# A change to a kernel

A Trainium2 kernel in raw Bass. Each change is traced through the code before it is run; then its result is given, and at the end why.

## The inputs

From the reference program:

~~~python
kernel_name = 'mk_flamingo_gated_d2_seqx_r8_fbb3c4'
~~~

The reference program's inputs, by name, type and shape:

~~~text
x: float32 [16, 128, 256]
ctx_2048: float32 [16, 128, 256]
g_xattn: float32 [2]
g_ffn: float32 [2]
L0_ffn_W_syn: float32 [1024, 256]
L0_ffn_b_syn: float32 [1024]
L0_ffn_W_out: float32 [256, 1024]
L0_ffn_b_out: float32 [256]
L0_ffn_gamma: float32 [256]
L0_ffn_beta: float32 [256]
L1_xattn_ssm_kernel: float32 [16, 256]
L1_xattn_D: float32 [16]
L1_ffn_gate_w: float32 [64, 256]
L1_ffn_w_gate_up: float32 [64, 352, 256]
L1_ffn_w_down: float32 [64, 256, 176]
L1_ffn_ws_gate_up: float32 [704, 256]
L1_ffn_ws_down: float32 [256, 352]
~~~

## The kernel

This version passes the check below. Parts that the changes do not touch are left out, as marked.

~~~python
import concourse.bass as bass
from concourse import mybir
from contextlib import ExitStack
def build(nc, x, ctxn, ctxT, ctxH, toep, gates_in, wsynT, woutT, bsyn, bout, gamma, beta, ssm_D,
          gateT, wexp, wd1, wsgu, wsd, out):
    f32, bf16, i32, u32 = mybir.dt.float32, mybir.dt.bfloat16, mybir.dt.int32, mybir.dt.uint32
    ALU = mybir.AluOpType
    ACT = mybir.ActivationFunctionType
    AX = mybir.AxisListType
    P = 128
    NT = 16
    D = 256
# ... lines 13 to 24 left out
    T = NT * P
    E = 64
    K = 6
    F = 176
    F1 = F - P
    GU = 368
    CAP = 256
    ROW = 272
    CT, CE, CW = D, D + 1, D + 1 + K
    FS = [(0, P), (P, P), (2 * P, 96)]
    FSH = 352
    MAXB = 96
    NPAIR = NT // 2
    xs_rows = nc.dram_tensor("xs_rows", (E * T + P, ROW), f32, kind="Internal").ap()
    rows_v = xs_rows[0:E * T, :].rearrange("(e c) d -> e c d", c=T)
    acc = [nc.dram_tensor(f"acc{i}", (T + 2 * P, D), f32, kind="Internal").ap() for i in range(2)]
    with ExitStack() as ctx:
        def sb(name, shape, dt=f32):
            return ctx.enter_context(nc.sbuf_tensor(name, shape, dt))
        def sem(name):
            return ctx.enter_context(nc.semaphore(name))
        X = sb("X", [P, NT, D])
        Z = sb("Z", [P, NT * N])
# ... lines 48 to 51 left out
        H2 = sb("H2", [P, NT, D])
# ... lines 53 to 62 left out
        ctx_s = sb("ctx_s", [P, 2, D])
# ... lines 64 to 67 left out
        hs = sb("hs", [P, 2, D])
        hTs = sb("hTs", [P, 2, 2, P])
        bsyn_b = sb("bsyn_b", [P, N])
        bout_b = sb("bout_b", [P, D])
        gam_b = sb("gam_b", [P, D])
        bet_b = sb("bet_b", [P, D])
        D_b = sb("D_b", [P, NH])
        ident = sb("ident", [P, P])
# ... lines 76 to 99 left out
        up = sb("up", [P, NT], u32); dn = sb("dn", [P, NT], u32)
# ... lines 101 to 106 left out
        bad_i = sb("bad_i", [P, 1], i32)
        H = Z[:, 0:NT * ROW].rearrange("p (t d) -> p t d", t=NT)
        back = [b.rearrange("p (t d) -> p t d", t=NT) for b in (qT[:, :, :, :].rearrange("p l b i -> p (l b i)"), Z[:, 0:NT * D])]
# ... lines 110 to 112 left out
        sil0 = H2f[:, 3072:3584].rearrange("p (a t) -> p a t", a=2)
        sil1 = H2f[0:F1, 3584:4096].rearrange("p (a t) -> p a t", a=2)
        qTf = qT[:, :, :, :].rearrange("p l b i -> p (l b i)")
        hid0 = qTf[:, 0:512].rearrange("p (a t) -> p a t", a=2)
        hid1 = qTf[:, 512:1024].rearrange("p (a t) -> p a t", a=2)
        xs_sb = Z[:, 8448:8448 + 8 * ROW].rearrange("p (a b d) -> p a b d", a=4, b=2)
        w_sb = Z[:, 10624:10624 + 4 * (2 * GU + D)].rearrange("p (a f) -> p a f", a=4)
        xT = qTf[:, 2176:2176 + 1024].rearrange("p (a k t) -> p a k t", a=2, k=2)
        wtf = wt[:, :, :].rearrange("p a n -> p (a n)")
        wsgu_sb = wtf[:, 0:2 * 2 * FSH].rearrange("p (k f) -> p k f", k=2)
        wgu_sb = w_sb[:, :, 0:2 * GU].rearrange("p a (k f) -> p a k f", k=2)
        wd0_sb = w_sb[:, :, 2 * GU:2 * GU + D]
        wd1_sb = wtf[:, 1408:1408 + 4 * D].rearrange("p (a d) -> p a d", a=4)
        hidf = hidden[:, :, :].rearrange("p a n -> p (a n)")
        oh = hidf[:, 0:4 * K * E].rearrange("p (a q k e) -> p a q k e", a=2, q=2, k=K)
        hidTf = hidT[:, :, :].rearrange("p a n -> p (a n)")
        prod = hidTf[:, 0:2 * K * E].rearrange("p (q k e) -> p q k e", q=2, k=K)
        y_sb = hidTf.rearrange("p (a b d) -> p a b d", a=4, b=2)
        hst = hidTf[:, 1024:1024 + 4 * D].rearrange("p (a q d) -> p a q d", a=2, q=2)
        fill = sb("fill", [P, 2, ROW])
        wsd_sb = sb("wsd_sb", [P, 3, D])
# ... lines 134 to 148 left out
        e6 = sb("e6", [P, 2, 2, K])
# ... lines 150 to 154 left out
        slotf = sb("slotf", [P, 2, K])
        slot = sb("slot", [P, NT, K], i32)
        wsel = sb("wsel", [P, 4, 2, K])
        wtok = sb("wtok", [P, 8, 2])
        toki = sb("toki", [P, 8, 2], i32)
        cnt_f = sb("cnt_f", [E, P])
        nb_i = sb("nb_i", [E, P], i32)
        nb_j = sb("nb_j", [E, P], i32)
        nb_b = sb("nb_b", [E, P], bf16)
        ov_s = sb("ov_s", [P, 12])
        ov_w = sb("ov_w", [P, 3, E])
        ov_c = sb("ov_c", [P, 2, E])
        bvals = sb("bvals", [P, 3, P])
        rows_f = sb("rows_f", [P, 3, P])
        gidx = sb("gidx", [P, P], i32)
        gvalid = sb("gvalid", [P, P])
# ... lines 171 to 177 stand in the diff
        pT, pA, pC, pY = banks[0:2], banks[2:4], banks[4:6], banks[6:8]
        r_turn, r_log = banks[0], [banks[1], banks[7]]
        s_up, s_y = banks[2:5], banks[5:7]
        junk = qT[:, :, :, :].rearrange("p l b i -> p (l b i)").bitcast(bf16).rearrange("p (t n) -> p t n", n=N)
        ajunk = hh[:, :, :].rearrange("p a n -> p (a n)").bitcast(bf16).rearrange("p (t n) -> p t n", n=N)
        x_in = [sem(f"x_in{c}") for c in range(4)]
        small_in = sem("small_in")
        wraw_in = sem("wraw_in")
        consts = sem("consts")
        w_ready = sem("w_ready")
        wabs_ready = sem("wabs_ready")
# ... lines 189 to 262 left out
        guA_done = sem("guA_done")
        guC_done = sem("guC_done")
        silA_done = sem("silA_done")
        silC_done = sem("silC_done")
        y_done = sem("y_done")
        y_ready = sem("y_ready")
        tok_ready = sem("tok_ready")
        nb_ready = sem("nb_ready")
        ov_done = sem("ov_done")
        bval_ready = sem("bval_ready")
        brow_done = sem("brow_done")
# ... lines 274 to 283 stand in the diff
        o_silu = sem("o_silu")
        o_hid = sem("o_hid")
        o_y = sem("o_y")
        o_yr = sem("o_yr")
# ... lines 288 to 294 stand in the diff
        xs_in = [sem(f"xs_in{s}") for s in range(4)]
        ctx_in = [sem("ctx_in0"), sem("ctx_in1")]
        head_in = [sem("head_in0"), sem("head_in1")]
        tick = {n: sem("tick_" + n) for n in ("pool", "dve", "sp", "pe", "act")}
        def alone(eng, name):
            eng.sem_inc(tick[name], 1)
        def there(t):
            return type(t) is not int or 0 <= t < NT
        def later(t):
            return type(t) is not int or t >= 2
        EARLY, LATE = 6, NT - 2
# ... lines 306 to 317 left out
        def _(sp):
# ... lines 319 to 331 left out
            with sp.Fori(1, NT // 2) as i:
                for par in range(2):
# ... lines 334 to 336 left out
                    alone(sp, "sp")
# ... lines 338 to 343 left out
            with sp.Fori(1, NH // 2) as i:
                for par in range(2):
# ... lines 346 to 348 left out
                    alone(sp, "sp")
# ... lines 350 to 355 left out
            def load_weights(e, s, done):
                sp.dma_start(w_sb[:, s, :], wexp[e]).then_inc(done, 16)
                sp.dma_start(wd1_sb[0:F1, s, :], wd1[e]).then_inc(done, 16)
            def load_rows(e, s):
                sp.dma_start(xs_sb[:, s].rearrange("p b d -> p (b d)"),
                             rows_v[e, 0:CAP, :].rearrange("(p b) d -> p (b d)", b=2)).then_inc(xs_in[s], 16)
            sp.wait_ge(o3_ready, 2 * NH)
            sp.wait_ge(wd1_zero, 1)
            for s in range(4):
                load_weights(s, s, w_in[s])
            sp.wait_ge(scattered, 16 * NT * K)
            for s in range(4):
                load_rows(s, s)
            with sp.Fori(1, E // 4) as i:
                for s in range(4):
                    e = 4 * i + s
                    sp.wait_ge(tok_ready, e - 3)
                    sp.wait_ge(y_done, e - 3)
# ... lines 374 to 392 stand in the diff
                             acc[0][c * 4 * P:(c + 1) * 4 * P, :].rearrange("(t p) d -> p t d", p=P)).then_inc(back_in[c], 16)
            for c in range(4):
                if c < 3:
                    sp.wait_ge(sum_done, c + 1)
                else:
                    sp.wait_ge(sum3_step, 2)
                sp.dma_start(out[4 * c:4 * c + 4].rearrange("t p d -> p t d"), X[:, 4 * c:4 * c + 4, :]).then_inc(out_done, 16)
            sp.wait_ge(out_done, 64)
        @block.gpsimd
        def _(pool):
            pool.memset(ident[:, :], 0.0)
# ... lines 404 to 408 left out
            pool.affine_select(out=ident[:, :], in_=ident[:, :], compare_op=ALU.not_equal, fill=1.0,
# ... lines 410 to 419 left out
            pool.memset(fill[:, :, :], 0.0).then_inc(p_step, 1)
            pool.wait_ge(p_step, 2)
            pool.affine_select(out=tri[:, :], in_=tri[:, :], compare_op=ALU.is_gt, fill=0.0,
                               base=0, pattern=[[1, P]], channel_multiplier=-1)
            pool.affine_select(out=trii[:, :], in_=trii[:, :], compare_op=ALU.is_ge, fill=0.0,
                               base=0, pattern=[[1, E]], channel_multiplier=-1)
            for t_, base, pat, cm in ((iota_e, 0, [[1, E]], 0), (iota_row, 0, [[T, E]], 0), (pid, 0, [[0, 1]], 1),
                                      (dump, E * T, [[0, 1]], 1)):
                pool.iota(t_[:, :], pattern=pat, base=base, channel_multiplier=cm, allow_small_or_imprecise_dtypes=True)
            pow_input(0)
            def pow_tile(t, ready, done):
                pool.wait_ge(ready, t + 1)
                alone(pool, "pool")
                pool.tensor_tensor(rstd[:, bass.ds(t, 1)], mv[:, t, 1:2], neghalf[:, 0:1], ALU.pow).then_inc(done, 1)
# ... lines 434 to 443 left out
            for a_ in acc:
                for c in range(T // P // 8):
                    pool.dma_start(a_[8 * c * P:8 * (c + 1) * P, :].rearrange("(p r) d -> p r d", r=8),
                                   fill[:, 0:1, 0:D].to_broadcast([P, 8, D])).then_inc(zeroed, 16)
                pool.dma_start(a_[T:T + 2 * P, :].rearrange("(p r) d -> p r d", r=2),
                               fill[:, 0:1, 0:D].to_broadcast([P, 2, D])).then_inc(zeroed, 16)
            pool.wait_ge(zeroed, 16 * 6)
            pool.iota(fill[:, :, CT:CT + 1], pattern=[[P, 2], [0, 1]], base=T, channel_multiplier=1,
                      allow_small_or_imprecise_dtypes=True).then_inc(c_done, 1)
            pool.wait_ge(c_done, 1)
            with pool.Fori(0, E) as i:
                pool.dma_start(rows_v[i, 0:CAP, :].rearrange("(p b) d -> p (b d)", b=2),
                               fill[:, :, :].rearrange("p b d -> p (b d)")).then_inc(filled, 16)
# ... lines 457 to 479 left out
            pool.memset(wd1_sb[:, :, :], 0.0).then_inc(wd1_zero, 1)
            pool.iota(H[:, :, CT:CT + 1], pattern=[[P, NT], [0, 1]], base=0, channel_multiplier=1, allow_small_or_imprecise_dtypes=True)
            pool.memset(H[:, :, CW + K:ROW], 0.0).then_inc(c_done, 1)
            pool.wait_ge(prod_done, NH)
            pool.memset(hid1[:, :, :], 0.0).then_inc(hid1_zero, 1)
# ... lines 485 to 487 left out
            pool.wait_ge(filled, 16 * E)
            for i in range(NPAIR // 2):
                for par in range(2):
                    u = 2 * i + par
                    pool.wait_ge(slots_ready, u + 1)
                    for q in range(2):
                        for k in range(K):
                            pool.indirect_dma_start(
                                out=xs_rows[:, :],
                                out_offset=bass.IndirectOffsetOnAxis(ap=slot[:, 2 * u + q, k:k + 1], axis=0),
# ... lines 498 to 509 stand in the diff
                alone(pool, "pool")
                if not (first and g < 2):
                    pool.wait_ge(added[s % 2], 32 * turn)
                    alone(pool, "pool")
                for j in range(2):
                    pool.indirect_dma_start(
                        out=acc[s % 2][:, :], out_offset=bass.IndirectOffsetOnAxis(ap=toki[:, g, j:j + 1], axis=0),
                        in_=y_sb[:, s, j, :], in_offset=None, compute_op=ALU.add).then_inc(added[s % 2], 16)
            for g in range(8):
                add_rows(0, g, True)
# ... lines 520 to 540 stand in the diff
            pool.tensor_tensor(X[:, 12:16, :], X[:, 12:16, :], back[0][:, 12:16, :], ALU.add).then_inc(sum3_step, 1)
        @block.tensor
        def _(pe):
            pe.wait_ge(consts, 1)
            def scores(b, par):
                pe.wait_ge(ctx_in[par], 16 * (b - par) + 32)
                pe.wait_ge(qn_ready, b + 1)
                if later(b):
                    pe.wait_ge(attn_ready, b - 1)
                for e in range(2):
                    m = pe.matmul(psum[:, par, e * D:(e + 1) * D], ctx_s[:, par, e * P:(e + 1) * P], qn[:, par, :],
                                  start=True, stop=True)
                m.then_inc(sc_done, 1)
            def mix(b, par):
# ... lines 555 to 558 left out
                for e in range(2):
                    m = pe.matmul(psum[:, 2, 0:D], vTs[:, par, e, :], attn[:, par, e, :], start=(e == 0), stop=(e == 1))
                m.then_inc(pv_done, 1)
            def turn(b, par):
# ... lines 563 to 565 left out
                for k in range(2):
                    m = pe.transpose(psum[:, 3, k * P:(k + 1) * P], hs[:, par, k * P:(k + 1) * P], ident[:, :])
# ... lines 568 to 594 left out
            def turn_hidden(b, par):
# ... lines 596 to 598 left out
                for c in range(8):
                    m = pe.transpose(psum[:, 2 + 2 * par + c // 4, (c % 4) * P:(c % 4 + 1) * P],
                                     hidden[:, par, c * P:(c + 1) * P], ident[:, :])
                m.then_inc(hidT_full, 1)
            def project(b, par):
# ... lines 604 to 606 left out
                for c in range(8):
                    m = pe.matmul(psum[:, par, 0:D], hidT[:, par, c * P:(c + 1) * P], wout[:, c, :], start=(c == 0), stop=(c == 7))
                m.then_inc(o_done, 1)
            def turn_q(b, par):
# ... lines 611 to 613 left out
                for k in range(2):
                    m = pe.transpose(psum[:, 6 + par, k * P:(k + 1) * P], hs[:, par, k * P:(k + 1) * P], ident[:, :])
# ... lines 616 to 637 left out
            def sum_queries(h, par):
                pe.wait_ge(halves_ready, h + 1)
                for l in range(2):
                    for s in range(HD // 2):
                        m = pe.matmul(psum[:, 4 * par + l, OS:OS + P], ident[:, :],
# ... lines 643 to 655 left out
            for b in range(NT):
                if b >= 4:
                    pe.wait_ge(x3_done, b - 3)
                for l in range(2):
                    m = pe.transpose(psum[:, b % 4, l * P:(l + 1) * P], OT[:, l, b, :], ident[:, :])
# ... lines 661 to 669 left out
            def logits(u, par):
                pe.wait_ge(h_ready, u + 1)
                for q in range(2):
                    for k in range(2):
                        m = pe.transpose(r_turn[:, k * CAP + q * P:k * CAP + (q + 1) * P],
                                         hst[:, par, q, k * P:(k + 1) * P], ident[:, :])
                m.then_inc(rT_full, 1)
                pe.wait_ge(rT_ready, u + 1)
                for q in range(2):
                    for k in range(2):
                        m = pe.matmul(r_log[par][:, E * q:E * q + E], xT[:, par, k, q * P:(q + 1) * P],
                                      gate_sb[:, k, :], start=(k == 0), stop=(k == 1))
                m.then_inc(logits_done, 1)
            def rank_and_share(u, par):
# ... lines 684 to 686 left out
                for c, (f0, fw) in enumerate(FS):
                    for g in range(2):
                        for k in range(2):
                            m = pe.matmul(s_up[c][0:fw, g * CAP:(g + 1) * CAP],
                                          wsgu_sb[:, k, g * FSH + f0:g * FSH + f0 + fw],
                                          xT[:, par, k, :], start=(k == 0), stop=(k == 1))
                    m.then_inc(sgu_done, 1)
                pe.wait_ge(shid_ready, 3 * u + 3)
                for j in range(2):
                    for c, (f0, fw) in enumerate(FS):
                        m = pe.matmul(s_y[par][:, j * D:(j + 1) * D], shid[0:fw, par, c, j * P:(j + 1) * P],
# ... lines 698 to 709 left out
            pe.matmul(pT[0][0:E, 0:P], macc[:, 0, :], ones[:, :], start=True, stop=True)
            pe.matmul(pT[0][:, P:P + E], ones[:, :], macc[:, 0, :], start=True, stop=True).then_inc(load_done, 1)
            pe.wait_ge(nb_ready, 1)
            pe.matmul(pT[1][:, 0:E], nb_b[:, :], trii[:, :], start=True, stop=True)
            pe.matmul(pT[1][:, E:2 * E], nb_b[:, :], tri[0:E, 0:E], start=True, stop=True).then_inc(ov_done, 1)
            pe.wait_ge(bval_ready, 1)
            for v in range(3):
                m = pe.matmul(pY[0][:, v * P:(v + 1) * P], bvals[:, v, :], ident[:, :], start=True, stop=True)
            m.then_inc(brow_done, 1)
            pe.wait_ge(ov_ready, 1)
            def transposes(i, s, first):
# ... lines 721 to 724 left out
                for j in range(2):
                    for k in range(2):
                        m = pe.transpose(pT[par][:, k * CAP + j * P:k * CAP + (j + 1) * P],
                                         xs_sb[:, s, j, k * P:(k + 1) * P], ident[:, :])
                m.then_inc(xT_full, 1)
            def up(i, s, first):
# ... lines 731 to 735 left out
                for g in range(2):
                    for k in range(2):
                        m = pe.matmul(pA[par][:, g * CAP:(g + 1) * CAP], wgu_sb[:, s, k, g * P:(g + 1) * P],
                                      xT[:, par, k, :], start=(k == 0), stop=(k == 1))
                m.then_inc(guA_done, 1)
                for k in range(2):
                    m = pe.matmul(pC[par][0:GU - 2 * P, 0:CAP], wgu_sb[:, s, k, 2 * P:GU],
                                  xT[:, par, k, :], start=(k == 0), stop=(k == 1))
                m.then_inc(guC_done, 1)
            def down(i, s):
                e, par = 4 * i + s, s % 2
                pe.wait_ge(xhid_ready, e + 1)
                for j in range(2):
                    pe.matmul(pY[par][:, j * D:(j + 1) * D], hid0[:, par, j * P:(j + 1) * P],
                              wd0_sb[:, s, :], start=True, stop=False)
                    m = pe.matmul(pY[par][:, j * D:(j + 1) * D], hid1[:, par, j * P:(j + 1) * P],
                                  wd1_sb[:, s, :], start=False, stop=True)
                m.then_inc(y_done, 1)
# ... lines 754 to 758 left out
            transposes(0, 2, False)
            up(0, 1, True)
            down(0, 0)
            transposes(0, 3, False)
            up(0, 2, False)
            down(0, 1)
            with pe.Fori(1, E // 4) as i:
                for s in range(4):
                    transposes(i, s, False)
                    up(i - (s == 0), (s - 1) % 4, False)
                    down(i - (s < 2), (s - 2) % 4)
# ... lines 770 to 794 stand in the diff
                                (bet_b, beta, D), (D_b, ssm_D, NH)):
                act.dma_start(dst[:, :], bc(src, n)).then_inc(small_in, 16)
            act.wait_ge(small_in, 96)
            act.activation(tg[:, :], gates[:, :], ACT.Tanh).then_inc(tg_ready, 1)
            def soft(b, par):
                act.wait_ge(smax_ready, b + 1)
                if later(b):
                    act.wait_ge(pv_done, b - 1)
                for e in range(2):
                    m = act.activation(attn[:, par, e, :], psum[:, par, e * D:(e + 1) * D], ACT.Exp,
                                       bias=nsmax[:, par, e:e + 1], scale=1.0 / 16, accum_out=asum[:, par, e:e + 1])
                m.then_inc(attn_ready, 1)
            def evac_h(b, par):
# ... lines 808 to 810 left out
                act.activation(hTs[:, par], psum[:, 3, 0:D].rearrange("p (k c) -> p k c", k=2), ACT.Copy).then_inc(hT_ready, 1)
# ... lines 812 to 818 left out
            for r in range(ROUNDS):
                act.wait_ge(thr_ready, r + 1)
                with act.Fori(NTD, NT) as t:
                    m = act.activation(ajunk[:, t - NTD, :], z[:, t, :], ACT.Sign, bias=nthr[:, bass.ds(t, 1)],
                                       accum_out=cnt[:, bass.ds(t, 1)])
# ... lines 824 to 826 left out
            for half in range(2):
                with act.Fori(NTD, NT) as t:
                    if half == 0:
                        m = act.activation(junk[:, t - NTD, :], z[:, t, :], ACT.Relu, bias=hib[:, bass.ds(t, 1)], scale=-BIG)
                    else:
                        m = act.activation(junk[:, t - NTD, :], junk[:, t - NTD, :], ACT.Sign, accum_out=below[:, bass.ds(t, 1)])
# ... lines 833 to 835 left out
            def evac_hidden(b, par):
# ... lines 837 to 839 left out
                act.activation(hidT[:, par, :].rearrange("p (a n) -> p a n", a=2), psum[:, 2 + 2 * par:4 + 2 * par, :],
                               ACT.Copy).then_inc(hidT_ready, 1)
            def evac_q(b, par):
                act.wait_ge(qT_full, b + 1)
                act.activation(qT[:, :, b, :], psum[:, 6 + par, 0:D].rearrange("p (k c) -> p k c", k=2), ACT.Copy).then_inc(qT_ready, 1)
# ... lines 845 to 850 left out
            def keep_sums(h, par):
                for l in range(2):
                    act.wait_ge(osum_done, 2 * h + l + 1)
                    act.activation(OT[:, l, :, bass.ds(h * HD, HD)],
                                       psum[:, 4 * par + l, OS:OS + P].rearrange("p (b j) -> p b j", j=HD), ACT.Copy).then_inc(o3_ready, 1)
# ... lines 856 to 858 left out
            def evac_x(u, par):
                act.wait_ge(rT_full, u + 1)
                act.activation(xT[:, par], r_turn[:, :].rearrange("p (k c) -> p k c", k=2), ACT.Copy).then_inc(rT_ready, 1)
            def exponents(u, par):
                act.wait_ge(negmax_ready, u + 1)
                for q in range(2):
                    act.activation(e64[:, par, q], lg[:, par, q], ACT.Exp, bias=negmax[:, par, q:q + 1],
                                   accum_out=sum64[:, par, q:q + 1])
                    m = act.activation(e6[:, par, q], top8[:, par, q, 0:K], ACT.Exp, bias=negmax[:, par, q:q + 1])
                m.then_inc(exp_done, 1)
            def shared_silu(u, par):
                for c, (f0, fw) in enumerate(FS):
                    act.wait_ge(sgu_done, 3 * u + c + 1)
                    act.activation(ssil[0:fw, par, c], s_up[c][0:fw, 0:CAP], ACT.Silu).then_inc(ssilu_done, 1)
# ... lines 873 to 883 left out
            def evac(e, par, first):
# ... lines 885 to 887 left out
                act.activation(xT[:, par], pT[par][:, :].rearrange("p (k c) -> p k c", k=2), ACT.Copy).then_inc(xT_ready, 1)
            def silu(e, par, first):
# ... lines 890 to 892 left out
                act.activation(sil0[:, par], pA[par][:, 0:CAP], ACT.Silu).then_inc(silA_done, 1)
                act.wait_ge(guC_done, e + 1)
                act.activation(sil1[:, par], pC[par][0:F1, 0:CAP], ACT.Silu).then_inc(silC_done, 1)
            evac(0, 0, True)
            evac(1, 1, True)
            silu(0, 0, True)
            evac(2, 0, False)
            silu(1, 1, True)
            evac(3, 1, False)
            silu(2, 0, False)
            with act.Fori(1, E // 2 - 1) as i:
                evac(2 * i + 2, 0, False)
                silu(2 * i + 1, 1, False)
                evac(2 * i + 3, 1, False)
# ... lines 907 to 919 stand in the diff
            def link(ins):
                v["k"] += 1
                ins.then_inc(v_step, 1)
                dve.wait_ge(v_step, v["at"] + v["k"])
            def tiles(lo_, hi_, per, body):
                start = v["at"] + v["k"]
                with dve.Fori(lo_, hi_) as i:
                    v["at"], v["k"] = start + (i - lo_) * per, 0
                    body(i)
                    assert v["k"] == per, (v["k"], per)
# ... lines 930 to 935 left out
            def moments(src, t, signal):
                alone(dve, "dve")
                link(dve.bn_stats(stats[:, 0, :], src))
                alone(dve, "dve")
                link(dve.bn_aggr(mvt[:, 0, :], stats[:, 0, :]))
                dve.tensor_tensor(mv[:, t, :], mvt[:, 0, :], eps2[:, :], ALU.add).then_inc(signal, 1)
            def input_moments(c):
                dve.wait_ge(x_in[c], 16)
                alone(dve, "dve")
                run(4 * c, 4 * c + 4, lambda t: dve.bn_stats(stats[:, t, :], X[:, t, :]))
                alone(dve, "dve")
# ... lines 947 to 957 left out
            def weight_scales():
# ... lines 959 to 962 left out
                link(dve.tensor_scalar(wsc[:, :], psum[:, 7, 0:2], 1.0 / (D * N), None, ALU.mult))
# ... lines 964 to 971 left out
            def query(b, par):
# ... lines 973 to 976 left out
                dve.tensor_scalar(qn[:, par, :], X[:, b, :], mv[:, b, 0:1], rstd[:, bass.ds(b, 1)], ALU.subtract, ALU.mult).then_inc(qn_ready, 1)
# ... lines 978 to 988 left out
            def add1(b, par):
                dve.wait_ge(pv_done, b + 1)
                m = dve.scalar_tensor_tensor(X[:, b, :], psum[:, 2, 0:D], tg[:, 0:1], X[:, b, :], ALU.mult, ALU.add)
# ... lines 992 to 994 left out
            def norm_h(b, par):
# ... lines 996 to 999 left out
                dve.tensor_scalar(hs[:, par, :], X[:, b, :], mv[:, b, 0:1], rstd[:, bass.ds(b, 1)], ALU.subtract, ALU.mult).then_inc(hs_ready, 1)
# ... lines 1001 to 1040 left out
            def count(t, at):
                return dve.tensor_scalar(junk[:, t, :], z[:, t, :], at[:, bass.ds(t, 1)], 0.0, ALU.is_ge, ALU.add,
                                         accum_out=cnt[:, bass.ds(t, 1)])
# ... lines 1044 to 1084 left out
            for t in range(NT):
# ... lines 1086 to 1088 left out
                alone(dve, "dve")
# ... lines 1090 to 1099 left out
            link(dve.tensor_tensor(m9s[:, :, :], iota9[:, None, :].to_broadcast([P, NT, 9]), t1[:, :, None].to_broadcast([P, NT, 9]), ALU.is_equal))
# ... lines 1101 to 1104 left out
            n_bad = dve.value_load(bad_i[0:1, 0:1], min_val=0, max_val=P)
            with dve.If(n_bad > 0):
                with dve.Fori(0, NT) as t:
# ... lines 1108 to 1111 left out
                    for q in range((TOPK - 1) // 8):
                        alone(dve, "dve")
# ... lines 1114 to 1116 left out
                        alone(dve, "dve")
# ... lines 1118 to 1120 left out
                    alone(dve, "dve")
# ... lines 1122 to 1124 left out
                    dve.tensor_copy(thr[:, bass.ds(t, 1)], m8[:, 0, (TOPK - 1) % 8:(TOPK - 1) % 8 + 1]).then_inc(p_step, 1)
# ... lines 1126 to 1129 left out
            def make_hidden(b, par):
                if later(b):
                    dve.wait_ge(hidT_full, b - 1)
                dve.scalar_tensor_tensor(hidden[:, par, :], z[:, b, :], thr[:, bass.ds(b, 1)], z[:, b, :], ALU.is_ge, ALU.mult).then_inc(hid_ready, 1)
            def residual(b, par):
                dve.wait_ge(o_done, b + 1)
                dve.wait_ge(h2b_done, b + 1)
                link(dve.scalar_tensor_tensor(H2[:, b, :], psum[:, par, 0:D], wsc[:, 1:2], H2[:, b, :], ALU.mult, ALU.add))
                moments(H2[:, b, :], b, var3_ready)
            def add2(b):
                dve.wait_ge(rstd3_ready, b + 1)
                link(dve.scalar_tensor_tensor(H2[:, b, :], H2[:, b, :], mv[:, b, 0:1], gam_b[:, :], ALU.subtract, ALU.mult))
                link(dve.scalar_tensor_tensor(X[:, b, :], H2[:, b, :], rstd[:, bass.ds(b, 1)], X[:, b, :], ALU.mult, ALU.add))
                moments(X[:, b, :], b, var4_ready)
            def query3(b, par):
# ... lines 1145 to 1147 left out
                dve.tensor_scalar(hs[:, par, :], X[:, b, :], mv[:, b, 0:1], rstd[:, bass.ds(b, 1)], ALU.subtract, ALU.mult).then_inc(qs_ready, 1)
# ... lines 1149 to 1158 left out
            def diag(h, par, i, first):
# ... lines 1160 to 1162 left out
                dve.scalar_tensor_tensor(tdiag[:, par, :], ident[:, :], D_b[:, bass.ds(h, 1)], toep_s[:, par, 0, :], ALU.mult, ALU.add).then_inc(tdiag_ready, 1)
            def times_q(h, par):
# ... lines 1165 to 1168 left out
                for d in range(HD):
                    n = HD - d
                    y = Y[:, :, :, at:at + n]
                    q0 = qT[:, :, :, bass.ds(h * HD, n)].rearrange("p l (g b) i -> p (l g) b i", g=2)
                    m = dve.tensor_tensor(R[:, :, :, d:HD, d], y, q0, ALU.mult)
                    if d:
                        q1 = qT[:, :, :, bass.ds(h * HD + d, n)].rearrange("p l (g b) i -> p (l g) b i", g=2)
# ... lines 1176 to 1191 left out
            def x3_stats(b):
                dve.wait_ge(x3_done, b + 1)
                alone(dve, "dve")
                dve.bn_stats(stats[:, b, :], X[:, b, :]).then_inc(stats_done, 1)
            def x3_moments(g):
                dve.wait_ge(stats_done, 4 * g + 4)
                alone(dve, "dve")
# ... lines 1199 to 1203 left out
            for b in range(NT):
                dve.wait_ge(o3T_done, b + 1)
                dve.scalar_tensor_tensor(X[:, b, :], psum[:, b % 4, 0:D], tg[:, 2:3], X[:, b, :], ALU.mult, ALU.add).then_inc(x3_done, 1)
# ... lines 1207 to 1215 left out
            def normalise(u, par):
                for q in range(2):
                    dve.tensor_scalar(hst[:, par, q, :], X[:, 2 * u + q, :], mv[:, 2 * u + q, 0:1], rstd[:, bass.ds(2 * u + q, 1)], ALU.subtract, ALU.mult)
                    m = dve.tensor_scalar(H[:, 2 * u + q, 0:D], X[:, 2 * u + q, :], mv[:, 2 * u + q, 0:1], rstd[:, bass.ds(2 * u + q, 1)], ALU.subtract, ALU.mult)
                m.then_inc(h_ready, 1)
            def choose(u, par):
                dve.wait_ge(logits_done, u + 1)
                link(dve.tensor_copy(lg[:, par], r_log[par][:, 0:2 * E].rearrange("p (q e) -> p q e", q=2)))
                alone(dve, "dve")
# ... lines 1225 to 1230 left out
                for q in range(2):
                    dve.tensor_copy(H[:, 2 * u + q, CE:CE + K], idxf[:, par, q, 0:K])
                for q in range(2):
                    m = dve.tensor_tensor(oh[:, par, q], iota_e[:, None, :].to_broadcast([P, K, E]),
                                          idxf[:, par, q, 0:K, None].to_broadcast([P, K, E]), ALU.is_equal)
                link(m)
                dve.tensor_reduce(mask[:, par], oh[:, par].rearrange("p q k e -> p q e k"), AX.X, ALU.max).then_inc(mask_ready, 1)
            def place(u, par):
# ... lines 1239 to 1242 left out
                for q in range(2):
                    dve.tensor_scalar(H[:, 2 * u + q, CW:CW + K], e6[:, par, q, :], den[:, q, 0:1], tg[:, 3:4], ALU.mult, ALU.mult)
# ... lines 1245 to 1249 left out
                for q in range(2):
                    m = dve.tensor_tensor(prod[:, q], oh[:, par, q], posr[:, q, None, :].to_broadcast([P, K, E]), ALU.mult)
# ... lines 1252 to 1256 left out
            def shared_hidden(u, par):
                for c, (f0, fw) in enumerate(FS):
                    dve.wait_ge(ssilu_done, 3 * u + c + 1)
                    dve.tensor_tensor(shid[0:fw, par, c], ssil[0:fw, par, c], s_up[c][0:fw, CAP:2 * CAP], ALU.mult).then_inc(shid_ready, 1)
            def shared_out(u, par):
                dve.wait_ge(sy_done, u + 1)
                for j in range(2):
                    m = dve.scalar_tensor_tensor(X[:, 2 * u + j, :], s_y[par][:, j * D:(j + 1) * D], tg[:, 3:4], X[:, 2 * u + j, :], ALU.mult, ALU.add)
# ... lines 1265 to 1282 left out
            link(dve.tensor_copy(cnt_f[:, :], pT[0][0:E, 0:P]))
            dve.tensor_copy(ov_c[:, 0, :], pT[0][:, P:P + E])
            link(dve.tensor_scalar(nb_i[:, :], cnt_f[:, :], float(-(CAP + 1 - P)), 0.0, ALU.add, ALU.max))
            link(dve.tensor_scalar(nb_j[:, :], nb_i[:, :], 7, None, ALU.logical_shift_right))
            dve.tensor_copy(nb_b[:, :], nb_j[:, :]).then_inc(nb_ready, 1)
            dve.wait_ge(ov_done, 1)
            link(dve.tensor_copy(ov_c[:, 1, :], pT[1][:, E:2 * E]))
            link(dve.tensor_scalar(ov_w[:, 0, :], pT[1][:, 0:E], pid[:, 0:1], 0.0, ALU.is_le, ALU.add, accum_out=ov_s[:, 0:1]))
            link(dve.tensor_scalar(ov_s[:, 1:2], ov_s[:, 0:1], float(E - 1), None, ALU.min))
            link(dve.scalar_tensor_tensor(ov_w[:, 1, :], iota_e[:, :], ov_s[:, 1:2], ov_c[:, 0, :], ALU.is_equal, ALU.mult, accum_out=ov_s[:, 2:3]))
            link(dve.scalar_tensor_tensor(ov_w[:, 2, :], iota_e[:, :], ov_s[:, 1:2], ov_c[:, 1, :], ALU.is_equal, ALU.mult, accum_out=ov_s[:, 3:4]))
            dve.tensor_scalar(ov_s[:, 5:6], ov_s[:, 1:2], float(T), None, ALU.mult)
            link(dve.tensor_scalar(ov_s[:, 4:5], ov_s[:, 3:4], pid[:, 0:1], -float(P), ALU.subtract, ALU.mult))
            link(dve.tensor_scalar(ov_s[:, 6:7], ov_s[:, 4:5], ov_s[:, 5:6], float(CAP), ALU.add, ALU.add))
            link(dve.tensor_scalar(ov_s[:, 8:9], ov_s[:, 2:3], -1.0, 0.0, ALU.add, ALU.max))
            link(dve.tensor_tensor(ov_s[:, 7:8], ov_s[:, 8:9], ov_s[:, 5:6], ALU.add))
            for r, c in enumerate((6, 7, 1)):
                m = dve.tensor_scalar(bvals[:, r, :], ident[:, :], 0.0, ov_s[:, c:c + 1], ALU.mult, ALU.add)
            m.then_inc(bval_ready, 1)
            dve.wait_ge(brow_done, 1)
            link(dve.tensor_copy(rows_f[:, :, :], pY[0][:, 0:3 * P].rearrange("p (v b) -> p v b", v=3)))
            link(dve.tensor_scalar(rows_f[:, 0, :], rows_f[:, 0, :], pid[:, 0:1], None, ALU.add))
            dve.tensor_tensor(gvalid[:, :], rows_f[:, 0, :], rows_f[:, 1, :], ALU.is_le)
            link(dve.tensor_scalar(gpad[:, :], rows_f[:, 0, :], dump[:, 0:1], -1.0, ALU.subtract, ALU.mult))
            link(dve.tensor_tensor(gpad[:, :], gpad[:, :], gvalid[:, :], ALU.mult))
# ... lines 1308 to 1320 stand in the diff
                dve.wait_ge(xs_in[s], 16 * (2 * i + g // 4) + 16)
                for j in range(2):
                    dve.scalar_tensor_tensor(wsel[:, s, j, :], xs_sb[:, s, j, CE:CE + K], iota_e[:, bass.ds(e, 1)],
                                             xs_sb[:, s, j, CW:CW + K], ALU.is_equal, ALU.mult, accum_out=wtok[:, g, j:j + 1])
                dve.tensor_copy(toki[:, g, :], xs_sb[:, s, :, CT]).then_inc(tok_ready, 1)
            def expert_hidden(e, par, first):
                if not first:
                    dve.wait_ge(y_done, e - 1)
                dve.wait_ge(silA_done, e + 1)
                dve.tensor_tensor(hid0[:, par], sil0[:, par], pA[par][:, CAP:2 * CAP], ALU.mult)
                dve.wait_ge(silC_done, e + 1)
                dve.tensor_tensor(hid1[0:F1, par], sil1[:, par], pC[par][64:64 + F1, 0:CAP], ALU.mult).then_inc(xhid_ready, 1)
            def weigh(i, g, first):
                e, s, par, turn = 8 * i + g, g % 4, g % 2, 4 * i + g // 2
                dve.wait_ge(tok_ready, e + 1)
                dve.wait_ge(y_done, e + 1)
                if not (first and g < 4):
                    dve.wait_ge(added[par], 32 * turn - 32)
                for j in range(2):
                    m = dve.tensor_scalar(y_sb[:, s, j, :], pY[par][:, j * D:(j + 1) * D], wtok[:, g, j:j + 1], None, ALU.mult)
# ... lines 1341 to 1345 left out
                    expert_hidden(g - 1, (g - 1) % 2, g < 3)
                if g >= 2:
                    weigh(0, g - 2, True)
            with dve.Fori(1, E // 8) as i:
                for g in range(8):
                    weights(i, g)
                    expert_hidden(8 * i + g - 1, (g - 1) % 2, False)
                    if g < 2:
                        weigh(i - 1, g + 6, False)
                    else:
                        weigh(i, g - 2, False)
# ... lines 1357 to 1381 stand in the diff
            for c in range(3):
                xc = X[:, 4 * c:4 * c + 4, :]
                dve.wait_ge(back_in[c], 16)
                dve.tensor_tensor(xc, xc, back[0][:, 4 * c:4 * c + 4, :], ALU.add).then_inc(sum_done, 1)
def kernel(**inputs):
    import numpy as np
    import concourse.bacc as bacc
    from concourse.bass_utils import run_bass_kernel_spmd
    def toeplitz(k):
        p = np.concatenate([np.zeros((16, 128), k.dtype), k], 1)
# ... lines 1392 to 1404 left out
    arrays = {
# ... lines 1406 to 1411 left out
        "wsynT": a["L0_ffn_W_syn"].T,
        "woutT": a["L0_ffn_W_out"].T,
# ... lines 1414 to 1422 left out
        "wsd": a["L1_ffn_ws_down"].T,
# ... lines 1424 to 1431 left out
~~~

## The check

Each version is built for the chip and then run in the instruction-level simulator with its race detector on. The run must end, and the outputs must be finite and agree with the reference within bounds. A version can fail by a data race, a semaphore race, a deadlock, NaN or inf, wrong values, a read of memory that it has not written, or a refusal by the build. The simulator fills memory that was never written with NaN and refuses most reads of bytes that still belong to an earlier tile.

## Change 1, to the kernel above

~~~diff
--- before.py
+++ after.py
@@ -171,7 +171,8 @@
         gpad = sb("gpad", [P, P])
         eb_i = sb("eb_i", [1, 2, P], i32)
         nov_i = sb("nov_i", [P, 1], i32)
-        gcol = sb("gcol", [P, 1], i32)
+        nov_j = sb("nov_j", [P, 1], i32)
+        gcol = sb("gcol", [P, 2], i32)
         ovcol = sb("ovcol", [P, 2])
         psum = ctx.enter_context(nc.psum_tensor("psum", [P, 8, 512], f32))
         banks = [psum[:, i, :] for i in range(8)]
@@ -274,10 +275,11 @@
         ov_ready = sem("ov_ready")
         padded = sem("padded")
         gcol_ready = sem("gcol_ready")
-        o_w = sem("o_w")
+        o_w = [sem("o_w0"), sem("o_w1")]
         o_col = sem("o_col")
         o_tok = sem("o_tok")
-        o_x = sem("o_x")
+        o_x = [sem("o_x0"), sem("o_x1")]
+        o_free = sem("o_free")
         o_T = sem("o_T")
         o_Tr = sem("o_Tr")
         o_gu = sem("o_gu")
@@ -288,7 +290,8 @@
         o_add = sem("o_add")
         zeroed = sem("zeroed")
         sum_done = sem("sum_done")
-        sum3_step, early_in = sem("sum3_step"), sem("early_in")
+        sum3_step = sem("sum3_step")
+        early_in = [sem(f"early_in{c}") for c in range(4)]
         back_in = [sem(f"back_in{c}") for c in range(4)]
         added = [sem(f"added{q}") for q in range(2)]
         w_in = [sem(f"w_in{s}") for s in range(4)]
@@ -374,19 +377,25 @@
                     load_rows(e, s)
                     load_weights(e, s, w_in[s])
             sp.wait_ge(ov_ready, 1)
-            sp.wait_ge(tok_ready, E - 3)
-            sp.wait_ge(y_done, E - 3)
-            n = sp.value_load(nov_i[0:1, 0:1], min_val=1, max_val=MAXB)
+            sp.wait_ge(tok_ready, E - 2)
+            sp.wait_ge(y_done, E - 2)
+            n = sp.value_load(nov_i[0:1, 0:1], min_val=1, max_val=MAXB // 2)
             with sp.Fori(0, n) as b:
-                e = sp.value_load(eb_i[0:1, 0, bass.ds(b, 1)], min_val=0, max_val=E - 1)
-                row = sp.value_load(eb_i[0:1, 1, bass.ds(b, 1)], min_val=0, max_val=E * T - P)
-                sp.wait_ge(o_yr, b + 1)
-                alone(sp, "sp")
-                sp.dma_start(xs_sb[:, 0, 0, :], xs_rows[bass.ds(row, P), :]).then_inc(o_x, 16)
-                load_weights(e, 0, o_w)
-            sp.wait_ge(o_yr, n + 1)
+                for j in range(2):
+                    e = sp.value_load(eb_i[0:1, 0, bass.ds(2 * b + j, 1)], min_val=0, max_val=E - 1)
+                    row = sp.value_load(eb_i[0:1, 1, bass.ds(2 * b + j, 1)], min_val=0, max_val=E * T)
+                    if j == 0:
+                        sp.wait_ge(o_yr, 2 * b + 1)
+                        alone(sp, "sp")
+                    sp.dma_start(xs_sb[:, j, 0, :], xs_rows[bass.ds(row, P), :]).then_inc(o_x[j], 16)
+                    load_weights(e, j, o_w[j])
+            sp.wait_ge(added[1], 32 * (E // 2))
+            for c in range(4):
+                sp.dma_start(back[1][:, 4 * c:4 * c + 4, :],
+                             acc[1][c * 4 * P:(c + 1) * 4 * P, :].rearrange("(t p) d -> p t d", p=P)).then_inc(early_in[c], 16)
+            sp.wait_ge(o_yr, 2 * n + 1)
             alone(sp, "sp")
-            sp.wait_ge(o_add, 16 * n)
+            sp.wait_ge(o_add, 32 * n)
             alone(sp, "sp")
             for c in range(4):
                 sp.dma_start(back[0][:, 4 * c:4 * c + 4, :],
@@ -498,12 +507,15 @@
                                 in_=H[:, 2 * u + q, :], in_offset=None).then_inc(scattered, 16)
             pool.wait_ge(ov_ready, 1)
             pool.wait_ge(scattered, 16 * NT * K)
-            n = pool.value_load(nov_i[0:1, 0:1], min_val=1, max_val=MAXB)
+            n = pool.value_load(nov_i[0:1, 0:1], min_val=1, max_val=MAXB // 2)
             with pool.Fori(0, n) as b:
                 pool.wait_ge(gcol_ready, b + 1)
                 alone(pool, "pool")
-                pool.indirect_dma_start(out=xs_rows[:, :], out_offset=bass.IndirectOffsetOnAxis(ap=gcol[:, 0:1], axis=0),
-                                        in_=fill[:, 0, :], in_offset=None).then_inc(padded, 16)
+                for j in range(2):
+                    pool.indirect_dma_start(out=xs_rows[:, :], out_offset=bass.IndirectOffsetOnAxis(ap=gcol[:, j:j + 1], axis=0),
+                                            in_=fill[:, j, :], in_offset=None).then_inc(padded, 16)
+                    pool.wait_ge(padded, 32 * b + 16 * j + 16)
+                    alone(pool, "pool")
             def add_rows(i, g, first):
                 e, s, turn = 8 * i + g, g % 4, 4 * i + g // 2
                 pool.wait_ge(y_ready, e + 1)
@@ -520,21 +532,19 @@
             with pool.Fori(1, E // 8) as i:
                 for g in range(8):
                     add_rows(i, g, False)
-            pool.wait_ge(o_w, 32)
-            pool.wait_ge(o_w, 32)
-            pool.wait_ge(added[1], 32 * (E // 2))
-            pool.dma_start(back[1][:, :, :], acc[1][0:T, :].rearrange("(t p) d -> p t d", p=P)).then_inc(early_in, 16)
             pool.wait_ge(added[0], 32 * (E // 2))
             with pool.Fori(0, n) as b:
-                pool.wait_ge(o_yr, b + 2)
-                alone(pool, "pool")
-                pool.indirect_dma_start(
-                    out=acc[0][:, :], out_offset=bass.IndirectOffsetOnAxis(ap=toki[:, 0, 0:1], axis=0),
-                    in_=y_sb[:, 0, 0, :], in_offset=None, compute_op=ALU.add).then_inc(o_add, 16)
-                pool.wait_ge(o_add, 16 * b + 16)
-                alone(pool, "pool")
+                for j in range(2):
+                    pool.wait_ge(o_yr, 2 * b + j + 2)
+                    alone(pool, "pool")
+                    pool.indirect_dma_start(
+                        out=acc[0][:, :], out_offset=bass.IndirectOffsetOnAxis(ap=toki[:, j, 0:1], axis=0),
+                        in_=y_sb[:, j, 0, :], in_offset=None, compute_op=ALU.add).then_inc(o_add, 16)
+                    pool.wait_ge(o_add, 32 * b + 16 * j + 16)
+                    alone(pool, "pool")
+                pool.sem_inc(o_free, 1)
             pool.wait_ge(base_ready, NPAIR)
-            pool.wait_ge(early_in, 16)
+            pool.wait_ge(early_in[3], 16)
             pool.tensor_tensor(X[:, 12:16, :], X[:, 12:16, :], back[1][:, 12:16, :], ALU.add).then_inc(sum3_step, 1)
             pool.wait_ge(sum3_step, 1)
             pool.wait_ge(back_in[3], 16)
@@ -770,25 +780,28 @@
             up(E // 4 - 1, 3, False)
             down(E // 4 - 1, 2)
             down(E // 4 - 1, 3)
-            n = pe.value_load(nov_i[0:1, 0:1], min_val=1, max_val=MAXB)
+            n = pe.value_load(nov_i[0:1, 0:1], min_val=1, max_val=MAXB // 2)
             with pe.Fori(0, n) as b:
-                pe.wait_ge(o_x, 16 * b + 16)
-                for k in range(2):
-                    m = pe.transpose(pT[0][:, k * P:(k + 1) * P], xs_sb[:, 0, 0, k * P:(k + 1) * P], ident[:, :])
-                m.then_inc(o_T, 1)
-                pe.wait_ge(o_w, 32 * b + 32)
-                pe.wait_ge(o_Tr, b + 1)
-                for g in range(2):
+                for j in range(2):
+                    pe.wait_ge(o_x[j], 16 * b + 16)
                     for k in range(2):
-                        pe.matmul(pA[0][:, g * P:(g + 1) * P], wgu_sb[:, 0, k, g * P:(g + 1) * P],
-                                  xT[:, 0, k, 0:P], start=(k == 0), stop=(k == 1))
-                for k in range(2):
-                    m = pe.matmul(pC[0][0:GU - 2 * P, 0:P], wgu_sb[:, 0, k, 2 * P:GU],
-                                  xT[:, 0, k, 0:P], start=(k == 0), stop=(k == 1))
-                m.then_inc(o_gu, 1)
-                pe.wait_ge(o_hid, b + 1)
-                pe.matmul(pY[0][:, 0:D], hid0[:, 0, 0:P], wd0_sb[:, 0, :], start=True, stop=False)
-                pe.matmul(pY[0][:, 0:D], hid1[:, 0, 0:P], wd1_sb[:, 0, :], start=False, stop=True).then_inc(o_y, 1)
+                        m = pe.transpose(pT[j][:, k * P:(k + 1) * P], xs_sb[:, j, 0, k * P:(k + 1) * P], ident[:, :])
+                    m.then_inc(o_T, 1)
+                for j in range(2):
+                    pe.wait_ge(o_w[j], 32 * b + 32)
+                    pe.wait_ge(o_Tr, 2 * b + j + 1)
+                    for g in range(2):
+                        for k in range(2):
+                            pe.matmul(pA[j][:, g * P:(g + 1) * P], wgu_sb[:, j, k, g * P:(g + 1) * P],
+                                      xT[:, j, k, 0:P], start=(k == 0), stop=(k == 1))
+                    for k in range(2):
+                        m = pe.matmul(pC[j][0:GU - 2 * P, 0:P], wgu_sb[:, j, k, 2 * P:GU],
+                                      xT[:, j, k, 0:P], start=(k == 0), stop=(k == 1))
+                    m.then_inc(o_gu, 1)
+                for j in range(2):
+                    pe.wait_ge(o_hid, 2 * b + j + 1)
+                    pe.matmul(pY[j][:, 0:D], hid0[:, j, 0:P], wd0_sb[:, j, :], start=True, stop=False)
+                    pe.matmul(pY[j][:, 0:D], hid1[:, j, 0:P], wd1_sb[:, j, :], start=False, stop=True).then_inc(o_y, 1)
         @block.scalar
         def _(act):
             for dst, src, n in ((gates, gates_in, 4), (bsyn_b, bsyn, N), (bout_b, bout, D), (gam_b, gamma, D),
@@ -907,13 +920,15 @@
                 silu(2 * i + 2, 0, False)
             silu(E - 1, 1, False)
             act.wait_ge(ov_ready, 1)
-            n = act.value_load(nov_i[0:1, 0:1], min_val=1, max_val=MAXB)
+            n = act.value_load(nov_i[0:1, 0:1], min_val=1, max_val=MAXB // 2)
             with act.Fori(0, n) as b:
-                act.wait_ge(o_T, b + 1)
-                act.activation(xT[:, 0, :, 0:P], pT[0][:, 0:CAP].rearrange("p (k c) -> p k c", k=2), ACT.Copy).then_inc(o_Tr, 1)
-                act.wait_ge(o_gu, b + 1)
-                act.activation(sil0[:, 0, 0:P], pA[0][:, 0:P], ACT.Silu)
-                act.activation(sil1[:, 0, 0:P], pC[0][0:F1, 0:P], ACT.Silu).then_inc(o_silu, 1)
+                for j in range(2):
+                    act.wait_ge(o_T, 2 * b + j + 1)
+                    act.activation(xT[:, j, :, 0:P], pT[j][:, 0:CAP].rearrange("p (k c) -> p k c", k=2), ACT.Copy).then_inc(o_Tr, 1)
+                for j in range(2):
+                    act.wait_ge(o_gu, 2 * b + j + 1)
+                    act.activation(sil0[:, j, 0:P], pA[j][:, 0:P], ACT.Silu)
+                    act.activation(sil1[:, j, 0:P], pC[j][0:F1, 0:P], ACT.Silu).then_inc(o_silu, 1)
         @block.vector
         def _(dve):
             v = {"at": 0, "k": 0}
@@ -1308,13 +1323,15 @@
             link(dve.tensor_tensor(gidx[:, :], gpad[:, :], rows_f[:, 0, :], ALU.add))
             dve.tensor_copy(eb_i[:, 0, :], rows_f[0:1, 2, :])
             dve.tensor_copy(eb_i[:, 1, :], rows_f[0:1, 0, :])
-            dve.tensor_scalar(nov_i[:, :], pT[1][:, E - 1:E], 1.0, None, ALU.max).then_inc(ov_ready, 1)
+            link(dve.tensor_scalar(nov_j[:, :], pT[1][:, E - 1:E], 1.0, 1.0, ALU.max, ALU.add))
+            dve.tensor_scalar(nov_i[:, :], nov_j[:, :], 1, None, ALU.logical_shift_right).then_inc(ov_ready, 1)
             dve.wait_ge(ov_ready, 1)
-            n = dve.value_load(nov_i[0:1, 0:1], min_val=1, max_val=MAXB)
-            dve.memset(ovcol[:, 1:2], 0.0).then_inc(o_yr, 1)
+            n = dve.value_load(nov_i[0:1, 0:1], min_val=1, max_val=MAXB // 2)
+            dve.memset(ovcol[:, 0:1], 0.0).then_inc(o_yr, 1)
+            dve.memset(ovcol[:, 1:2], 0.0).then_inc(o_free, 1)
             with dve.Fori(0, n) as b:
-                dve.tensor_copy(gcol[:, :], gidx[:, bass.ds(b, 1)]).then_inc(gcol_ready, 1)
-                dve.wait_ge(padded, 16 * b + 16)
+                dve.tensor_copy(gcol[:, :], gidx[:, bass.ds(2 * b, 2)]).then_inc(gcol_ready, 1)
+                dve.wait_ge(padded, 32 * b + 32)
                 alone(dve, "dve")
             def weights(i, g):
                 e, s = 8 * i + g, g % 4
@@ -1357,25 +1374,28 @@
             expert_hidden(E - 1, 1, False)
             weigh(E // 8 - 1, 6, False)
             weigh(E // 8 - 1, 7, False)
-            dve.wait_ge(added[0], 32 * (E // 2))
+            dve.wait_ge(added[0], 32 * (E // 2) - 32)
+            dve.wait_ge(added[1], 32 * (E // 2) - 32)
             with dve.Fori(0, n) as b:
-                dve.tensor_copy(ovcol[:, 0:1], rows_f[:, 2, bass.ds(b, 1)]).then_inc(o_col, 1)
-                dve.wait_ge(o_x, 16 * b + 16)
+                dve.tensor_copy(ovcol[:, :], rows_f[:, 2, bass.ds(2 * b, 2)]).then_inc(o_col, 1)
                 dve.wait_ge(o_col, b + 1)
-                alone(dve, "dve")
-                dve.scalar_tensor_tensor(wsel[:, 0, 0, :], xs_sb[:, 0, 0, CE:CE + K], ovcol[:, 0:1],
-                                         xs_sb[:, 0, 0, CW:CW + K], ALU.is_equal, ALU.mult, accum_out=wtok[:, 0, 0:1])
-                dve.tensor_copy(toki[:, 0, 0:1], xs_sb[:, 0, 0, CT:CT + 1]).then_inc(o_tok, 1)
-                dve.wait_ge(o_silu, b + 1)
-                dve.tensor_tensor(hid0[:, 0, 0:P], sil0[:, 0, 0:P], pA[0][:, P:2 * P], ALU.mult)
-                dve.tensor_tensor(hid1[0:F1, 0, 0:P], sil1[:, 0, 0:P], pC[0][64:64 + F1, 0:P], ALU.mult).then_inc(o_hid, 1)
-                dve.wait_ge(o_tok, b + 1)
-                dve.wait_ge(o_y, b + 1)
-                dve.tensor_scalar(y_sb[:, 0, 0, :], pY[0][:, 0:D], wtok[:, 0, 0:1], None, ALU.mult).then_inc(o_yr, 1)
-                dve.wait_ge(o_add, 16 * b + 16)
-                alone(dve, "dve")
-            dve.wait_ge(early_in, 16)
+                for j in range(2):
+                    dve.wait_ge(o_x[j], 16 * b + 16)
+                    dve.wait_ge(o_free, b + 1)
+                    alone(dve, "dve")
+                    dve.scalar_tensor_tensor(wsel[:, j, 0, :], xs_sb[:, j, 0, CE:CE + K], ovcol[:, j:j + 1],
+                                             xs_sb[:, j, 0, CW:CW + K], ALU.is_equal, ALU.mult, accum_out=wtok[:, j, 0:1])
+                    dve.tensor_copy(toki[:, j, 0:1], xs_sb[:, j, 0, CT:CT + 1]).then_inc(o_tok, 1)
+                for j in range(2):
+                    dve.wait_ge(o_silu, 2 * b + j + 1)
+                    dve.tensor_tensor(hid0[:, j, 0:P], sil0[:, j, 0:P], pA[j][:, P:2 * P], ALU.mult)
+                    dve.tensor_tensor(hid1[0:F1, j, 0:P], sil1[:, j, 0:P], pC[j][64:64 + F1, 0:P], ALU.mult).then_inc(o_hid, 1)
+                for j in range(2):
+                    dve.wait_ge(o_tok, 2 * b + j + 1)
+                    dve.wait_ge(o_y, 2 * b + j + 1)
+                    dve.tensor_scalar(y_sb[:, j, 0, :], pY[j][:, 0:D], wtok[:, j, 0:1], None, ALU.mult).then_inc(o_yr, 1)
             for c in range(3):
+                dve.wait_ge(early_in[c], 16)
                 xc = X[:, 4 * c:4 * c + 4, :]
                 m = dve.tensor_tensor(xc, xc, back[1][:, 4 * c:4 * c + 4, :], ALU.add)
             link(m)
~~~

### Trace

1. Hunks in order.
 - `nov_j` is new, and `gcol` grows to `[P, 2]`: 8 bytes per partition in all, before any padding.
 - `o_w`, `o_x` become pairs, `o_free` is new, `early_in` becomes four.
 - SP: overflow blocks go in pairs into `xs_sb`/`w_sb` slots 0 and 1, `row` may reach E*T, and the `back[1]` load moves here in four pieces.
 - Pool: two padding DMAs per trip; two adds per trip, then `sem_inc(o_free)`; its `back[1]` load and its `o_w` and `added[1]` waits go.
 - PE and ACT: banks `pT[j]`, `pA[j]`, `pC[j]`, `pY[j]` and halves j of `xT`, `sil*`, `hid*`.
 - DVE: n = (max(nov,1)+1)>>1, pairs in both loops, the start wait on `added[0]` lowered to 32*(E//2)-32 and one on `added[1]` added, a per-trip `o_free` wait, `early_in[c]` waits.

2. Trip count. `nov_j` is max(nov,1)+1, linked, then shifted right by 1. nov 0 or 1 gives 1, 5 gives 3, 96 gives 97>>1 = 48 = `MAXB // 2`. The shift from an i32 tile has the form of the `nb_j` line. `eb_i`, `gidx` and `rows_f` are 128 wide, while the largest index is 2*47+1 = 95. `ov_ready` rises on the last DVE instruction, and the DVE queue is FIFO, so `eb_i` is written by then. PE overwrites `pT[1]` only after `pe.wait_ge(ov_ready, 1)`.

3. With nov odd, what is block number nov? `ov_s[:,0]` counts E, the min makes it 63, and the row is 63*T + 256 + 128*(nov − start63), which is one block past expert 63's last. For count 2048, nb = (2048−129)>>7 = 14, so row = 63*2048+256+1792 = E*T. `xs_rows` has E*T+P rows, so the slice fits, and `max_val=E * T` admits it.
 Are those rows written? `gvalid` is 0 there (row > last valid), so `gidx` equals the row itself and the padding DMA writes `fill` there. If the row is E*T, the dump rows receive the same fill. With nov = 0 both blocks belong to expert 63 at CAP and CAP+128, handled alike.
 The fill's weight columns are 0, so y = 0. Its tokens are T+p for j=0 and T+P+p for j=1, inside `acc`'s T+2P rows and unique within one DMA. The values hold.

4. Padding loop. Trip 0: DVE writes both `gcol` columns, `gcol_ready` 1; Pool issues j=0, waits `padded` 16, issues j=1, waits 32; DVE waits 32*0+32. Trip 1: 48, 64, DVE 64. So no two padding DMAs are in flight together although both may hit dump rows, and `gcol` is rewritten only after both have landed. SP's reads come after `tok_ready` 62, which DVE raises after this loop.

5. First SP trip: are slots 0 and 1 free? Their last users are e=60 and e=61. `tok_ready` >= 62 means `weights` of e=61 finished; `y_done` >= 62 means `down` of 61 finished, and PE matmuls complete in order, so its transposes are done too. The raise from E-3 to E-2 covers slot 1 exactly. `o_yr` 1 comes from the memset.
 Trip b+1 waits `o_yr` 2b+3, that is 1 plus both outputs of every trip through b. Each output waited on `o_y`, which follows all PE reads of slots j, and DVE's own reads of `xs_sb` precede. The j=1 DMAs follow the same wait.

6. `o_x[j]` rises by 16 and `o_w[j]` by 32 per trip. Could a later DMA meet an earlier wait? Trip b+1's DMAs are issued after `o_yr` 2b+3, and by then PE and DVE have passed their trip-b waits. One semaphore per slot also means that the two loads of one trip cannot fill each other's count.

7. DVE start waits: 32*32−32 = 992 on each. `added[0]` gets 32 per even expert. e=60 is the 31st, taking it to 992; e=62 (turn 31) is issued only after Pool sees 992. So 992 proves e=60 landed. e=61 likewise takes `added[1]` to 992. Overflow writes `y_sb[:, 0/1, 0]` (last readers 60, 61) and `toki[:, 0/1]` (last readers 56, 57). The adds still possible, 62 and 63, read `y_sb` slots 2, 3 and `toki` 6, 7. Lowering the wait is sound.

8. Reuse inside the loop. `o_free` begins at 1 by the memset, and Pool adds 1 after both adds of a trip are waited for. DVE trip 0 waits 1, trip 1 waits 2, the last waits n. Two engines increment it: can Pool's first increment stand in for the memset's? Pool needs `o_yr` 3, which DVE raises after its trip-0 `o_free` wait. So the increments are ordered. `toki`, `y_sb` are thus rewritten only after the adds read them. `ovcol` and `wtok` are DVE-only, with `o_col` and `o_tok` waits before their use as scalars.

9. Pool adds: `o_yr` 2b+j+2 gives 2, 3, then 4, 5, matching 1 plus outputs. `o_add` waits are 16, 32, 48, 64; SP's final wait is 32*n. Accumulates to `acc[0]` are therefore serial, after `added[0]` 1024, as the Trainium skill's DMA page demands for accumulating DMAs.

10. PSUM. At entry, do older readers linger? PE has passed `down` of 63, behind `xhid_ready` 64, so ACT's and DVE's reads of `pA`, `pC` are done. The wait in `up` for `xT` is on unprinted lines that the change leaves alone. `pY` writes follow `o_hid`, after DVE's `weigh` of 62 and 63.
 Within a trip: ACT reads bank 0 while PE transposes into 1; ACT reads 2 and 4 while PE fills 3 and 5; DVE reads 2, 4 after `o_silu` 2b+1 while ACT is on 3, 5; DVE reads 6 after `o_y` 2b+1 while PE writes 7. The PSUM page's collision rule is bank by quadrant, and no bank is shared here. PE's next transposes wait on `o_x`, hence on all of trip b.

11. SBUF halves. ACT rewrites `xT[:, j]` after `o_T`, later in PE order than the previous trip's matmuls. `hid0[:, j]` is written after `o_silu`, which follows `o_gu`, which follows the previous `down` in PE order. `sil*[:, j]` is rewritten after `o_gu`, which follows the earlier DVE reads through `o_hid` or `xhid_ready`. Shapes match: `pT[j][:, 0:256]` splits into k=2, c=128.

12. `back[1]` on SP. It waits `added[1]` 1024 = 32 experts × 32, so `acc[1]` is final; overflow adds touch only `acc[0]`. The destination Z[:, 0:4096] was scatter source `H`; SP waited `scattered` in full. `xs_sb` begins at Z column 8448. Each piece has its own semaphore; DVE waits `early_in[0..2]`, Pool `early_in[3]`. `back[0]` overwrites `hid0`, `hid1` and `xT` only after `o_yr` 2n+1. The removed Pool waits on `o_w` guarded nothing that remains.

13. Is there a cycle? SP's loop needs DVE's `o_yr`; DVE needs PE, ACT and Pool's `o_free`; Pool's loop needs only `o_yr` and `o_add`. SP's `added[1]` wait comes after its loop, and those adds precede Pool's overflow loop. `early_in` is waited for only after the DVE and Pool loops. Nothing closes a cycle. Six more semaphores come; the printed declarations plus the unprinted range look short of the 256 on the core, of which some are reserved.

14. Weighing up: every traced count agrees, and no fault was reached. The riskiest new access is DVE's write of `toki[:, 1]` and `y_sb[:, 1, 0]` while base adds may still run. `dve.wait_ge(added[1], 32 * (E // 2) - 32)` closes it on the first trip, and `dve.wait_ge(o_free, b + 1)` on later ones. The forecast is that this version passes.

Verdict before the run: it passes the check (chance of passing: 86 in 100).

### Result

The version passed the check. It also gave the right result on a Trainium2 chip.

## Why change 1 passed

A near version failed with a data race:

~~~text
RaceCondition: Single-core race (core 0)
WRITE(xs_rows) without proper synchronization with prior op WRITE(xs_rows) that updates padded to 16, but this WRITE only waited on padded >= 0. Both are SDMA packets (numbered per (queue, engine) ring, over the whole run, in the order their producers registered them): prior is packet #166 on SWDGE queue 0 (qPoolDynamic) engine 0; current is packet #167 on SWDGE queue 0 (qPoolDynamic) engine 0: same ring (engine 0), but no packet from #166 up to (not including) #167 carries DMB or WB, and a bit on the later packet itself orders nothing before it. Remedy: DMB or WB on the earlier packet (or one [cut]
[cut]
~~~

From that version to this one:

~~~diff
--- before.py
+++ after.py
@@ -515,4 +515,6 @@
                     pool.indirect_dma_start(out=xs_rows[:, :], out_offset=bass.IndirectOffsetOnAxis(ap=gcol[:, j:j + 1], axis=0),
                                             in_=fill[:, j, :], in_offset=None).then_inc(padded, 16)
+                    pool.wait_ge(padded, 32 * b + 16 * j + 16)
+                    alone(pool, "pool")
             def add_rows(i, g, first):
                 e, s, turn = 8 * i + g, g % 4, 4 * i + g // 2
~~~

The easiest place to break was the padding loop. The change issues two indirect DMAs into `xs_rows` per trip.

By the code, `gidx` sends every partition whose row is valid to its dump row, so the j=0 and j=1 DMAs can name the same row. The DMA page's rule decides the case: two DMAs on one engine or queue are not ordered, and only the full completion count orders them. `pool.wait_ge(padded, 32 * b + 16 * j + 16)` supplies that. It gives 16 and 32 on the first trip, 48 and 64 on the second.

The near version lacks only that wait and its `alone`. The message names a prior WRITE(xs_rows) that takes `padded` to 16 and a later one that "only waited on padded >= 0". Those are likely j=0 and j=1 of trip 0. They share engine 0's ring, and the message says the ring orders nothing here, in agreement with the page.

Before the change one DMA per trip was enough. Pool waited `gcol_ready` b+1, which DVE raised only after `padded` reached 16 times the trips done.

Every DMA aimed at a dump row writes zero-weight `fill`, so wrong values from the near version look unlikely on a chip (not run).

The trace in hindsight. Step 4 decided it: it ran `padded` through 16, 32, 48, 64 and concluded that no two padding DMAs are in flight together "although both may hit dump rows". That is the hazard in the near version's message. Step 14 names the `toki` and `y_sb` writes as riskiest instead; the lines it cites do close them. Recounted: 97>>1 = 48, 1919>>7 = 14, 31 × 32 = 992, six more semaphores. Step 10 left the `xT` wait in `up` to unprinted lines, and step 13 guessed the semaphore total; the clean build and run settle both for this version.

To carry over. When a loop that issued one indirect DMA per trip is widened to two, check whether both can name the same destination rows and, if so, that a wait on the first one's full count stands before the second; sharing a queue does not order them.
